# Prelude rebalanced in the modulated-linear plus GRU kernel: load order, engine assignment of set-up work, per-gate weight splitting, residual add moved to VectorE

A Trainium2 kernel in raw Bass, reviewed for correctness before it was run.

## The reference

~~~python
import numpy as np
import jax
import jax.numpy as jnp
def _softmax(x, axis=-1):
    return jax.nn.softmax(x, axis=axis)
def _gelu(x):
    return jax.nn.gelu(x, approximate=True)
def _silu(x):
    return jax.nn.silu(x)
def _sigmoid(x):
    return jax.nn.sigmoid(x)
def _layernorm(x, axis=-1, eps=1e-05):
    m = jnp.mean(x, axis=axis, keepdims=True)
    v = jnp.var(x, axis=axis, keepdims=True)
    return (x - m) / jnp.sqrt(v + eps)
def _scatter_add(tgt, idx, src, axis=0):
    return tgt.at[idx].add(src)
def _segment_sum(src, seg, n):
    return jax.ops.segment_sum(src, seg, n)
kernel_name = 'mk_cond_resid_d2_seqx_r4_0b37c4'
def setup_inputs(seed: int=0):
    np.random.seed(seed)
    _w = jnp.asarray
    def _rec_inputs():
        import jax
        import jax.numpy as jnp
        _rk = jax.random.key(seed)
        x = -0.000125 + 0.9999 * jax.random.normal(jax.random.fold_in(_rk, 1), (8, 256, 256), jnp.float32)
        _lenS = 256 - jax.random.randint(jax.random.fold_in(_rk, 7), (8,), 0, max(1, 256 // 4) + 1, jnp.int32)
        _lenS2 = 256 - jax.random.randint(jax.random.fold_in(_rk, 8), (8,), 0, max(1, 256 // 4) + 1, jnp.int32)
        cond_1024 = 0.00513981 + 1.0024 * jax.random.normal(jax.random.fold_in(_rk, 11), (8, 256), jnp.float32)
        return (x, cond_1024)
    x, cond_1024 = _rec_inputs()
    def _L0_cond_setup():
        import jax, jax.numpy as jnp
        import numpy as np
        IN_FEATURES = 256
        OUT_FEATURES = 256
        BATCH = 32
        SEQ = 256
        EPS = 1e-08
        key = jax.random.key(seed)
        k1, k2, k3 = jax.random.split(key, 3)
        Efou = jax.random.normal(k1, (BATCH, SEQ, IN_FEATURES), dtype=jnp.float32)
        y = jax.random.normal(k2, (BATCH, IN_FEATURES), dtype=jnp.float32)
        weight = jax.random.normal(k3, (IN_FEATURES, OUT_FEATURES), dtype=jnp.float32)
        return {'Efou': Efou, 'y': y, 'weight': weight}
    _L0_cond_all = _L0_cond_setup()
    _L0_cond_in = {k: v for k, v in _L0_cond_all.items() if k in ('weight',)}
    del _L0_cond_all
    def _L1_cond_setup():
        import jax, jax.numpy as jnp
        import numpy as np
        B, T, C = (64, 128, 256)
        key = jax.random.key(seed)
        ks = jax.random.split(key, 17)
        s_in = 1.0 / np.sqrt(C)
        def lin(kw, kb, fan_in):
            s = 1.0 / np.sqrt(fan_in)
            W = jax.random.uniform(kw, (C, fan_in), jnp.float32, -s, s)
            b = jax.random.uniform(kb, (C,), jnp.float32, -s, s)
            return (W, b)
        Wxz, bxz = lin(ks[0], ks[1], C)
        Whz, bhz = lin(ks[2], ks[3], C)
        Wxr, bxr = lin(ks[4], ks[5], C)
        Whr, bhr = lin(ks[6], ks[7], C)
        Wxh, bxh = lin(ks[8], ks[9], C)
        Whh, bhh = lin(ks[10], ks[11], C)
        Whq, bhq = lin(ks[12], ks[13], C)
        X = jax.random.normal(ks[14], (B, T, C), jnp.float32)
        h0 = jax.random.normal(ks[15], (B, C), jnp.float32)
        return {'X': X, 'h0': h0, 'Wxz': Wxz, 'bxz': bxz, 'Whz': Whz, 'bhz': bhz, 'Wxr': Wxr, 'bxr': bxr, 'Whr': Whr, 'bhr': bhr, 'Wxh': Wxh, 'bxh': bxh, 'Whh': Whh, 'bhh': bhh, 'Whq': Whq, 'bhq': bhq}
    _L1_cond_all = _L1_cond_setup()
    _L1_cond_in = {k: v for k, v in _L1_cond_all.items() if k in ('Wxz', 'bxz', 'Whz', 'bhz', 'Wxr', 'bxr', 'Whr', 'bhr', 'Wxh', 'bxh', 'Whh', 'bhh', 'Whq', 'bhq')}
    del _L1_cond_all
    return {'x': x, 'cond_1024': cond_1024, 'L0_cond_weight': _L0_cond_in['weight'], 'L1_cond_Wxz': _L1_cond_in['Wxz'], 'L1_cond_bxz': _L1_cond_in['bxz'], 'L1_cond_Whz': _L1_cond_in['Whz'], 'L1_cond_bhz': _L1_cond_in['bhz'], 'L1_cond_Wxr': _L1_cond_in['Wxr'], 'L1_cond_bxr': _L1_cond_in['bxr'], 'L1_cond_Whr': _L1_cond_in['Whr'], 'L1_cond_bhr': _L1_cond_in['bhr'], 'L1_cond_Wxh': _L1_cond_in['Wxh'], 'L1_cond_bxh': _L1_cond_in['bxh'], 'L1_cond_Whh': _L1_cond_in['Whh'], 'L1_cond_bhh': _L1_cond_in['bhh'], 'L1_cond_Whq': _L1_cond_in['Whq'], 'L1_cond_bhq': _L1_cond_in['bhq']}
def reference(x, cond_1024, L0_cond_weight, L1_cond_Wxz, L1_cond_bxz, L1_cond_Whz, L1_cond_bhz, L1_cond_Wxr, L1_cond_bxr, L1_cond_Whr, L1_cond_bhr, L1_cond_Wxh, L1_cond_bxh, L1_cond_Whh, L1_cond_bhh, L1_cond_Whq, L1_cond_bhq):
    import jax
    import jax.numpy as jnp
    def _L0_cond_ref(Efou, y, weight):
        import jax, jax.numpy as jnp
        import numpy as np
        IN_FEATURES = 256
        OUT_FEATURES = 256
        BATCH = 32
        SEQ = 256
        EPS = 1e-08
        scale = 1.0 / np.sqrt(np.float32(weight.shape[0]))
        ys = y * scale
        d = jax.lax.rsqrt(jnp.einsum('bi,io->bo', ys * ys, weight * weight) + EPS)
        out = jnp.einsum('bsi,io->bso', Efou * ys[:, None, :], weight) * d[:, None, :]
        return out
    def _L1_cond_ref(X, h0, Wxz, bxz, Whz, bhz, Wxr, bxr, Whr, bhr, Wxh, bxh, Whh, bhh, Whq, bhq):
        import jax, jax.numpy as jnp
        import numpy as np
        B, T, C = (64, 128, 256)
        Xz = jnp.einsum('btc,hc->tbh', X, Wxz) + bxz
        Xr = jnp.einsum('btc,hc->tbh', X, Wxr) + bxr
        Xh = jnp.einsum('btc,hc->tbh', X, Wxh) + bxh
        def step(H, xs):
            xz, xr, xh = xs
            Z = jax.nn.sigmoid(xz + H @ Whz.T + bhz)
            R = jax.nn.sigmoid(xr + H @ Whr.T + bhr)
            H_tilda = jnp.tanh(xh + R * H @ Whh.T + bhh)
            H_new = Z * H + (1.0 - Z) * H_tilda
            Y = H_new @ Whq.T + bhq
            return (H_new, Y)
        _, Ys = jax.lax.scan(step, h0, (Xz, Xr, Xh))
        return jnp.transpose(Ys, (1, 0, 2))
    x = x + _L0_cond_ref(x, cond_1024, L0_cond_weight)
    x = x + _L1_cond_ref(x, cond_1024, L1_cond_Wxz, L1_cond_bxz, L1_cond_Whz, L1_cond_bhz, L1_cond_Wxr, L1_cond_bxr, L1_cond_Whr, L1_cond_bhr, L1_cond_Wxh, L1_cond_bxh, L1_cond_Whh, L1_cond_bhh, L1_cond_Whq, L1_cond_bhq)
    return x
_drawn_inputs = setup_inputs
def setup_inputs(seed=0):
    import zlib
    import numpy as np
    out = dict(_drawn_inputs(seed))
    spreads = {}
    factors = {'L1_cond_bxz': 25.497,
     'L1_cond_Whz': 3.857,
     'L1_cond_bhz': 27.414,
     'L1_cond_Wxr': 21.502,
     'L1_cond_bxr': 64.0,
     'L1_cond_Whr': 50.116,
     'L1_cond_bhr': 64.0,
     'L1_cond_bxh': 5.111,
     'L1_cond_bhh': 5.653}
    for name, (base, spread) in spreads.items():
        noise = np.random.default_rng([zlib.crc32(name.encode()), seed]).standard_normal(out[name].shape)
        drawn = base * np.exp(spread * noise) if base else spread * noise
        out[name] = jnp.asarray(drawn.astype(out[name].dtype))
    for name, factor in factors.items():
        out[name] = (out[name] * factor).astype(out[name].dtype)
    return out
~~~

## The kernel before

This version passed the check below.

~~~python
import concourse.bass as bass
from concourse import mybir
from contextlib import ExitStack
def modulated_linear_then_gru(
    nc: bass.Bass,
    x_cm: bass.AP,
    cond_cm: bass.AP,
    w_mod_cm: bass.AP,
    w_in_cm: bass.AP,
    w_rec_cm: bass.AP,
    w_out_cm: bass.AP,
    gate_bias: bass.AP,
    z_bias: bass.AP,
    out_bias: bass.AP,
    out: bass.AP,
):
    fp32 = mybir.dt.float32
    bf16 = mybir.dt.bfloat16
    ALU = mybir.AluOpType
    ACT = mybir.ActivationFunctionType
    P = 128
    KC = x_cm.shape[1]
    C = P * KC
    B = cond_cm.shape[2]
    T = x_cm.shape[2] // B
    BLOCK = 16
    BC = BLOCK * B
    SLOTS = 2 * BLOCK
    NB = T // BLOCK
    GROUPS = 4
    GC = T * B // GROUPS
    PARTS = 3
    Z_GROUPS = PARTS + 1
    R, Z, G = 0, 1, 2
    EPS = 1e-8
    SCALE = float(C) ** -0.5
    ctx = ExitStack()
    with ctx:
        def sb(name, shape, dt=fp32):
            return ctx.enter_context(nc.sbuf_tensor(name, shape, dt))
        def pb(name):
            return ctx.enter_context(nc.psum_tensor(name, [P, 512], fp32))
        def sem(name):
            return ctx.enter_context(nc.semaphore(name))
        x = sb("x", [P, KC, T * B])
        x1 = sb("x1", [P, KC, T * B])
        cond = sb("cond", [P, KC, B])
        w_mod = sb("w_mod", [P, KC, C])
        w_in = sb("w_in", [P, 3, KC, C])
        w_out = sb("w_out", [P, KC, C])
        w_rec = sb("w_rec", [P, 3, KC, C])
        w_rec_rest = sb("w_rec_rest", [P, 3, KC, C])
        w_part = [sb(f"w_part{i}", [P, 3, KC, C], bf16) for i in range(PARTS)]
        bq = sb("bq", [P, KC])
        bias_rows = sb("bias_rows", [2, 2, C])
        ones = sb("ones", [2, 1])
        gate_bias_cm = sb("gate_bias_cm", [P, 2, KC])
        bias_wide = sb("bias_wide", [P, KC, 2, BC])
        z_bx_bh = sb("z_bx_bh", [P, 2, KC])
        bias_z = sb("bias_z", [P, KC])
        z_in = sb("z_in", [P, 2, KC, BLOCK, B])
        ys = sb("ys", [P, KC, B])
        ys_sq = sb("ys_sq", [P, KC, B])
        w_mod_sq = sb("w_mod_sq", [P, KC, C])
        d_sq = sb("d_sq", [P, KC, B])
        minus_half = sb("minus_half", [P, KC, B])
        d = sb("d", [P, KC, B])
        xs = sb("xs", [P, KC, T, B])
        lin = sb("lin", [P, KC, T, B])
        PART = 3 * B
        hidden = sb("hidden", [P, KC, SLOTS, 2 * PART])
        hidden_parts = sb("hidden_parts", [P, KC, SLOTS, PARTS, B])
        r_hidden = sb("r_hidden", [P, KC, PARTS, B])
        z_pre = sb("z_pre", [P, KC, B])
        scan_mul = sb("scan_mul", [P, KC, PART])
        result = sb("result", [P, 2, KC, BC])
        hidden_bf = hidden[:, :, :, :].bitcast(bf16)
        hidden_parts_bf = hidden_parts[:, :, :, :, :].rearrange("p k s g b -> p k s (g b)").bitcast(bf16)
        r_hidden_bf = r_hidden[:, :, :, :].rearrange("p k g b -> p k (g b)").bitcast(bf16)
        every_chunk = slice(0, KC)
        def h_scanned(k, slot):
            return hidden[:, k, slot, 2:PART:3]
        def h_scanned_high(k, slot):
            return hidden_bf[:, k, slot, 5:2 * PART:6]
        def h_word(k, slot, part=0):
            return hidden_parts[:, k, slot, part, :]
        def h_parts(k, slot, lo, hi):
            return hidden_parts_bf[:, k, slot, 2 * B * lo + 1:2 * B * hi:2]
        def rh_parts(k, lo, hi):
            return r_hidden_bf[:, k, 2 * B * lo + 1:2 * B * hi:2]
        chunk_bank = [[pb(f"chunk_bank{p}{k}") for k in range(KC)] for p in range(2)]
        z_bank = pb("z_bank")
        z_rec_bank = pb("z_rec_bank")
        y_bank = pb("y_bank")
        r_bank = pb("r_bank")
        r_gate = [bank[:, KC * BC:KC * BC + B] for bank in (r_bank, z_bank)]
        lin_bank = chunk_bank
        def pre(parity, gate, m, lo, hi):
            if gate == Z:
                return z_bank[:, m * BC + lo * B:m * BC + hi * B]
            at = 0 if gate == R else BC
            return chunk_bank[parity][m][:, at + lo * B:at + hi * B]
        ld_cond, ld_wmod, ld_bias, ld_bq = sem("ld_cond"), sem("ld_wmod"), sem("ld_bias"), sem("ld_bq")
        ld_zbias = sem("ld_zbias")
        ld_x = [sem(f"ld_x{i}") for i in range(GROUPS)]
        ld_win, ld_wrec, ld_wout = sem("ld_win"), sem("ld_wrec"), sem("ld_wout")
        dve_step = sem("dve_step")
        ys_ready = sem("ys_ready")
        wsq_ready = sem("wsq_ready")
        dsq_ready = sem("dsq_ready")
        d_sq_ready = sem("d_sq_ready")
        exponent_ready = sem("exponent_ready")
        d_ready = sem("d_ready")
        bias_ready = sem("bias_ready")
        bias_summed = sem("bias_summed")
        wide_ready = sem("wide_ready")
        gates_seeded = sem("gates_seeded")
        in0_ready = sem("in0_ready")
        part_ready = sem("part_ready")
        rest_ready = sem("rest_ready")
        z_ready = sem("z_ready")
        xs_ready = sem("xs_ready")
        linp_ready = sem("linp_ready")
        lin_ready = sem("lin_ready")
        x1_ready = sem("x1_ready")
        y_ready = sem("y_ready")
        res_ready = sem("res_ready")
        stored = [sem(f"stored{q}") for q in range(2)]
        pre_r = [sem(f"pre_r{k}") for k in range(KC)]
        z_seeded = sem("z_seeded")
        rec_z = sem("rec_z")
        pre_g = [sem(f"pre_g{k}") for k in range(KC)]
        r_ready = [sem(f"r_ready{k}") for k in range(KC)]
        g_ready = [sem(f"g_ready{k}") for k in range(KC)]
        rh_ready = [sem(f"rh_ready{k}") for k in range(KC)]
        rh_rest = [sem(f"rh_rest{k}") for k in range(KC)]
        rh_rest2 = [sem(f"rh_rest2{k}") for k in range(KC)]
        pre_z = sem("pre_z")
        h_ready = [sem(f"h_ready{k}") for k in range(KC)]
        h_packed = sem("h_packed")
        h_rest = [sem(f"h_rest{k}") for k in range(KC)]
        h_rest2 = [sem(f"h_rest2{k}") for k in range(KC)]
        block = ctx.enter_context(nc.Block())
        @block.sync
        def _(sp):
            sp.dma_start(cond[:, :, :], cond_cm).then_inc(ld_cond, 16)
            for q in range(2):
                sp.sem_inc(stored[q], 16)
            for k in range(KC):
                sp.sem_inc(g_ready[k], 1)
            sp.dma_start(x[:, :, 0:GC], x_cm[:, :, 0:GC]).then_inc(ld_x[0], 16)
            sp.dma_start(w_rec[:, :, :, :], w_rec_cm).then_inc(ld_wrec, 16)
            for i in range(1, GROUPS):
                at = slice(i * GC, (i + 1) * GC)
                sp.dma_start(x[:, :, at], x_cm[:, :, at]).then_inc(ld_x[i], 16)
                if i == 1:
                    sp.dma_start(w_out[:, :, :], w_out_cm).then_inc(ld_wout, 16)
                if i == 2:
                    sp.dma_start(w_in[:, :, :, :], w_in_cm).then_inc(ld_win, 16)
            for n in range(NB):
                sp.wait_ge(res_ready, (n + 1) * KC)
                sp.dma_start(out[:, :, (n + 1) * BC:(n + 2) * BC], result[:, n % 2, :, :]).then_inc(stored[n % 2], 16)
            for q in range(2):
                sp.wait_ge(stored[q], 16 + 16 * (NB // 2))
        @block.gpsimd
        def _(pool):
            nc.gpsimd.memset(minus_half[:, :, :], -0.5).then_inc(exponent_ready, 1)
            pool.wait_ge(exponent_ready, 1)
            pool.wait_ge(d_sq_ready, 1)
            nc.gpsimd.tensor_tensor(d[:, :, :], d_sq[:, :, :], minus_half[:, :, :], ALU.pow).then_inc(d_ready, 1)
            pool.wait_ge(bias_ready, 2)
            for gate in range(2):
                wide = nc.gpsimd.tensor_copy(bias_wide[:, :, gate, :],
                                             gate_bias_cm[:, gate, :].unsqueeze(2).to_broadcast([P, KC, BC]))
            wide.then_inc(wide_ready, 1)
            for i in range(GROUPS):
                pool.wait_ge(lin_ready, i + 1)
                for k in range(KC):
                    add = nc.gpsimd.tensor_tensor(
                        x1[:, k, i * GC:(i + 1) * GC],
                        lin[:, k, :, :].rearrange("p t b -> p (t b)")[:, i * GC:(i + 1) * GC],
                        x[:, k, i * GC:(i + 1) * GC], ALU.add)
                add.then_inc(x1_ready, 1)
        @block.scalar
        def _(act):
            act.dma_start(w_mod[:, :, :], w_mod_cm).then_inc(ld_wmod, 16)
            act.dma_start(bias_rows[:, :, :], gate_bias[0:2, :, :]).then_inc(ld_bias, 16)
            act.dma_start(z_bx_bh[:, :, :], z_bias).then_inc(ld_zbias, 16)
            act.dma_start(bq[:, :], out_bias).then_inc(ld_bq, 16)
            act.wait_ge(ld_wrec, 16)
            nc.scalar.activation(w_part[0][:, :, :, :], w_rec[:, :, :, :], ACT.Copy).then_inc(part_ready, 1)
            act.wait_ge(rest_ready, 1)
            nc.scalar.activation(w_part[1][:, :, :, :], w_rec_rest[:, :, :, :], ACT.Copy).then_inc(part_ready, 1)
            def seed_z(parity, j):
                nc.scalar.activation(
                    z_rec_bank[:, 0:KC * Z_GROUPS * B].rearrange("p (m g b) -> p m g b", m=KC, g=Z_GROUPS)[:, :, PARTS, :],
                    z_in[:, parity, :, j, :], ACT.Copy).then_inc(z_seeded, 1)
            def seed_gate(parity, gate, k):
                nc.scalar.activation(chunk_bank[parity][k][:, gate * BC:(gate + 1) * BC], bias_wide[:, k, gate, :],
                                     ACT.Copy).then_inc(gates_seeded, 1)
            act.wait_ge(wide_ready, 1)
            act.wait_ge(lin_ready, 3)
            for i in range(2 * KC):
                seed_gate(0, i // KC, i % KC)
            act.wait_ge(z_seeded, 1)
            for t in range(T):
                p, j, n = t // BLOCK % 2, t % BLOCK, t // BLOCK
                for k in range(KC):
                    act.wait_ge(pre_r[k], t + 1)
                    nc.scalar.activation(r_gate[k], pre(p, R, k, j, j + 1), ACT.Sigmoid).then_inc(r_ready[k], 1)
                act.wait_ge(pre_z, t + 1)
                nc.scalar.activation(scan_mul[:, :, 2::3], z_pre[:, :, :], ACT.Sigmoid, scale=-1.0)
                for k in range(KC):
                    act.wait_ge(pre_g[k], t + 1)
                    nc.scalar.activation(hidden[:, k, (t - 1) % SLOTS, 3:3 + PART:3], pre(p, G, k, j, j + 1),
                                         ACT.Tanh).then_inc(g_ready[k], 1)
                if t + 1 < T:
                    seed_z((t + 1) // BLOCK % 2, (t + 1) % BLOCK)
                if n + 1 < NB and j in (4, 5, 6, 7):
                    if j == 4:
                        act.wait_ge(lin_ready, GROUPS)
                    seed_gate(1 - p, (j - 4) // KC, j % KC)
        @block.vector
        def _(dve):
            done = [0]
            def own(ins):
                done[0] += 1
                ins.then_inc(dve_step, 1)
                dve.wait_ge(dve_step, done[0])
            def split_h(slot, t1):
                for k in range(KC):
                    dve.wait_ge(h_ready[k], t1)
                    nc.vector.tensor_tensor(h_word(k, slot, 1), h_scanned(k, slot), h_scanned_high(k, slot), ALU.subtract
                                            ).then_inc(h_rest[k], 1)
                for k in range(KC):
                    dve.wait_ge(h_rest[k], t1)
                    nc.vector.tensor_tensor(h_word(k, slot, 2), h_word(k, slot, 1), h_parts(k, slot, 1, 2), ALU.subtract
                                            ).then_inc(h_rest2[k], 1)
                nc.vector.tensor_copy(h_word(every_chunk, slot), h_scanned(every_chunk, slot)).then_inc(h_packed, 1)
                nc.vector.tensor_copy(hidden[:, :, slot, 4:4 + PART:3], h_scanned(every_chunk, slot))
            dve.wait_ge(ld_cond, 16)
            own(nc.vector.tensor_scalar(ys[:, :, :], cond[:, :, :], SCALE, None, ALU.mult))
            nc.vector.tensor_tensor(ys_sq[:, :, :], ys[:, :, :], ys[:, :, :], ALU.mult).then_inc(ys_ready, 1)
            dve.wait_ge(ld_wmod, 16)
            nc.vector.tensor_tensor(w_mod_sq[:, :, :], w_mod[:, :, :], w_mod[:, :, :], ALU.mult).then_inc(wsq_ready, 1)
            def scale_x(i):
                dve.wait_ge(ld_x[i], 16)
                steps = slice(i * T // GROUPS, (i + 1) * T // GROUPS)
                for k in range(KC):
                    mul = nc.vector.tensor_tensor(
                        xs[:, k, steps, :], x[:, k, i * GC:(i + 1) * GC].rearrange("p (t b) -> p t b", b=B),
                        ys[:, k, :].unsqueeze(1).to_broadcast([P, T // GROUPS, B]), ALU.mult)
                mul.then_inc(xs_ready, 1)
            def modulate(i):
                dve.wait_ge(linp_ready, i + 1)
                steps = slice(i * T // GROUPS, (i + 1) * T // GROUPS)
                for k in range(KC):
                    mul = nc.vector.tensor_tensor(
                        lin[:, k, steps, :], lin_bank[i % 2][k][:, :].rearrange("p (t b) -> p t b", b=B),
                        d[:, k, :].unsqueeze(1).to_broadcast([P, T // GROUPS, B]), ALU.mult)
                mul.then_inc(lin_ready, 1)
            def take_z(parity, m):
                nc.vector.tensor_scalar(z_in[:, parity, m, :, :].rearrange("p s b -> p (s b)"),
                                        z_bank[:, m * BC:(m + 1) * BC], bias_z[:, m:m + 1], None, ALU.add)
            scale_x(0)
            dve.wait_ge(dsq_ready, 1)
            nc.vector.tensor_scalar(d_sq[:, :, :], z_rec_bank[:, 0:KC * B].rearrange("p (k b) -> p k b", k=KC),
                                    EPS, None, ALU.add).then_inc(d_sq_ready, 1)
            for k in range(KC):
                nc.vector.tensor_copy(h_scanned(k, SLOTS - 1), cond[:, k, :]).then_inc(h_ready[k], 1)
            split_h(SLOTS - 1, 1)
            nc.vector.memset(scan_mul[:, :, 0::3], 0.0)
            nc.vector.memset(scan_mul[:, :, 1::3], -1.0)
            nc.vector.memset(ones[:, :], 1.0).then_inc(bias_ready, 1)
            scale_x(1)
            dve.wait_ge(part_ready, 1)
            nc.vector.tensor_tensor(w_rec_rest[:, :, :, :], w_rec[:, :, :, :], w_part[0][:, :, :, :],
                                    ALU.subtract).then_inc(rest_ready, 1)
            dve.wait_ge(d_ready, 1)
            modulate(0)
            scale_x(2)
            modulate(1)
            scale_x(3)
            dve.wait_ge(bias_summed, 1)
            nc.vector.tensor_copy(gate_bias_cm[:, :, :], z_rec_bank[:, KC * B:KC * B + 2 * KC]
                                  .rearrange("p (g k) -> p g k", g=2)).then_inc(bias_ready, 1)
            dve.wait_ge(part_ready, 2)
            nc.vector.tensor_tensor(w_part[2][:, :, :, :], w_rec_rest[:, :, :, :], w_part[1][:, :, :, :],
                                    ALU.subtract).then_inc(rest_ready, 1)
            modulate(2)
            dve.wait_ge(ld_zbias, 16)
            own(nc.vector.tensor_tensor(bias_z[:, :], z_bx_bh[:, 0, :], z_bx_bh[:, 1, :], ALU.add))
            modulate(3)
            dve.wait_ge(in0_ready, 1)
            for m in range(KC):
                take_z(0, m)
            for m in range(KC):
                at = (m * Z_GROUPS + PARTS) * B
                seed = nc.vector.tensor_scalar(z_rec_bank[:, at:at + B], z_bank[:, m * BC:m * BC + B],
                                               bias_z[:, m:m + 1], None, ALU.add)
            seed.then_inc(z_seeded, 1)
            dve.wait_ge(ld_bq, 16)
            def finish(n, k):
                if k == 0:
                    dve.wait_ge(y_ready, n + 1)
                    dve.wait_ge(stored[n % 2], 16 + 16 * (n // 2))
                nc.vector.scalar_tensor_tensor(
                    out=result[:, n % 2, k, :], in0=y_bank[:, k * BC:(k + 1) * BC], scalar=bq[:, k:k + 1],
                    in1=x1[:, k, n * BC:(n + 1) * BC], op0=ALU.add, op1=ALU.add).then_inc(res_ready, 1)
            for t in range(T):
                p, j, n = t // BLOCK % 2, t % BLOCK, t // BLOCK
                before = (t - 1) % SLOTS
                for k in range(KC):
                    dve.wait_ge(r_ready[k], t + 1)
                    nc.vector.tensor_tensor(r_hidden[:, k, 0, :], r_gate[k], h_scanned(k, before),
                                            ALU.mult).then_inc(rh_ready[k], 1)
                for k in range(KC):
                    dve.wait_ge(rh_ready[k], t + 1)
                    nc.vector.tensor_tensor(r_hidden[:, k, 1, :], r_hidden[:, k, 0, :], rh_parts(k, 0, 1),
                                            ALU.subtract).then_inc(rh_rest[k], 1)
                for k in range(KC):
                    dve.wait_ge(rh_rest[k], t + 1)
                    nc.vector.tensor_tensor(r_hidden[:, k, 2, :], r_hidden[:, k, 1, :], rh_parts(k, 1, 2),
                                            ALU.subtract).then_inc(rh_rest2[k], 1)
                dve.wait_ge(rec_z, t + 1)
                nc.vector.tensor_reduce(
                    z_pre[:, :, :], z_rec_bank[:, 0:KC * Z_GROUPS * B].rearrange(
                        "p (m g b) -> p m b g", m=KC, g=Z_GROUPS),
                    axis=mybir.AxisListType.X, op=ALU.add).then_inc(pre_z, 1)
                if n > 0 and j in (4, 5):
                    finish(n - 1, j - 4)
                if n + 1 < NB and j in (8, 9):
                    if j == 8:
                        dve.wait_ge(z_ready, n + 1)
                    take_z(1 - p, j - 8)
                for k in range(KC):
                    dve.wait_ge(g_ready[k], t + 2)
                    nc.vector.tensor_tensor_scan(hidden[:, k, t % SLOTS, 0:PART], scan_mul[:, k, :],
                                                 hidden[:, k, before, 2:2 + PART], 0.0, ALU.mult, ALU.add
                                                 ).then_inc(h_ready[k], 1)
                split_h(t % SLOTS, t + 2)
            for k in range(KC):
                finish(NB - 1, k)
        @block.tensor
        def _(pe):
            def product(cols, w, m, moving, first):
                for k in range(KC):
                    mm = nc.tensor.matmul(cols, w[:, k, m * P:(m + 1) * P], moving(k),
                                          start=(first and k == 0), stop=True, skip_group_check=True)
                return mm
            def in_tile(n, parity, gate, m, k):
                first = k == 0 and gate == Z and m == 0
                return nc.tensor.matmul(pre(parity, gate, m, 0, BLOCK), w_in[:, gate, k, m * P:(m + 1) * P],
                                        x1[:, k, n * BC:(n + 1) * BC],
                                        start=first, stop=True, skip_group_check=True)
            def out_tile(parity, m, k):
                return nc.tensor.matmul(y_bank[:, m * BC:(m + 1) * BC], w_out[:, k, m * P:(m + 1) * P],
                                        h_word(k, slice(parity * BLOCK, (parity + 1) * BLOCK)),
                                        start=(m == 0 and k == 0), stop=True, skip_group_check=True)
            def bulk(n, j):
                p = n % 2
                m, k = j % 4 // KC, j % KC
                if j < 4:
                    if n > 0:
                        mm = out_tile(1 - p, m, k)
                        if j == 3:
                            mm.then_inc(y_ready, 1)
                elif n + 1 < NB:
                    if j == 8:
                        pe.wait_ge(gates_seeded, 2 * KC * (n + 2))
                    if j == 4:
                        pe.wait_ge(x1_ready, 1 + (n + 1) * GROUPS // NB)
                    mm = in_tile(n + 1, 1 - p, (Z, R, G)[j // 4 - 1], m, k)
                    if j == 7:
                        mm.then_inc(z_ready, 1)
            def rec(cols, gate, m, k, wp, moving, first=False):
                return nc.tensor.matmul(cols, w_part[wp][:, gate, k, m * P:(m + 1) * P], moving,
                                        start=first, stop=True, skip_group_check=True)
            pe.wait_ge(ys_ready, 1)
            pe.wait_ge(wsq_ready, 1)
            for m in range(KC):
                mm = product(z_rec_bank[:, m * B:(m + 1) * B], w_mod_sq, m, lambda k: ys_sq[:, k, :], m == 0)
            mm.then_inc(dsq_ready, 1)
            pe.wait_ge(ld_bias, 16)
            pe.wait_ge(bias_ready, 1)
            for gate in range(2):
                for k in range(KC):
                    at = KC * B + gate * KC + k
                    mm = nc.tensor.matmul(z_rec_bank[:, at:at + 1], bias_rows[:, gate, k * P:(k + 1) * P], ones[:, :],
                                          start=False, stop=True, skip_group_check=True)
            mm.then_inc(bias_summed, 1)
            pe.wait_ge(ld_wmod, 16)
            for i in range(GROUPS):
                pe.wait_ge(xs_ready, i + 1)
                if i >= 2:
                    pe.wait_ge(lin_ready, i - 1)
                for m in range(KC):
                    mm = product(lin_bank[i % 2][m][:, :], w_mod, m,
                                 lambda k: xs[:, k, i * T // GROUPS:(i + 1) * T // GROUPS, :]
                                 .rearrange("p t b -> p (t b)"), True)
                mm.then_inc(linp_ready, 1)
            pe.wait_ge(ld_win, 16)
            pe.wait_ge(lin_ready, 3)
            pe.wait_ge(x1_ready, 1)
            for gate in (Z, R, G):
                if gate == R:
                    pe.wait_ge(gates_seeded, 2 * KC)
                for m in range(KC):
                    for k in range(KC):
                        mm = in_tile(0, 0, gate, m, k)
                if gate == Z:
                    mm.then_inc(in0_ready, 1)
            pe.wait_ge(rest_ready, 2)
            def gate_products(gate, t, p, j, parts, ready, bank1_read, rest, rest2, done):
                def products(m, k, w_parts, part):
                    for wp in range(w_parts):
                        mm = rec(pre(p, gate, m, j, j + 1), gate, m, k, wp, parts(k, part, part + 1))
                    return mm
                pe.wait_ge(ready[0], t + 1)
                products(0, 0, 3, 0)
                pe.wait_ge(bank1_read, t + 1)
                products(1, 0, 3, 0)
                pe.wait_ge(ready[1], t + 1)
                products(0, 1, 3, 0)
                products(1, 1, 3, 0)
                for k in range(KC):
                    pe.wait_ge(rest[k], t + 1)
                    products(0, k, 2, 1)
                pe.wait_ge(rest2[0], t + 1)
                products(0, 0, 1, 2)
                products(1, 0, 2, 1)
                pe.wait_ge(rest2[1], t + 1)
                products(0, 1, 1, 2).then_inc(done[0], 1)
                products(1, 1, 2, 1)
                products(1, 0, 1, 2)
                products(1, 1, 1, 2).then_inc(done[1], 1)
            for t in range(T):
                p, j, n = t // BLOCK % 2, t % BLOCK, t // BLOCK
                before = (t - 1) % SLOTS
                gate_products(R, t, p, j, lambda k, lo, hi: h_parts(k, before, lo, hi) if lo else h_scanned_high(k, before),
                              h_ready, g_ready[1], h_rest, h_rest2, pre_r)
                pe.wait_ge(z_seeded, t + 1)
                pe.wait_ge(h_packed, t + 1)
                for m in range(KC):
                    for k in range(KC):
                        for wp in range(PARTS):
                            mm = rec(z_rec_bank[:, m * Z_GROUPS * B:(m * Z_GROUPS + PARTS) * B], Z, m, k, wp,
                                     h_parts(k, before, 0, PARTS), m == 0 and k == 0 and wp == 0)
                mm.then_inc(rec_z, 1)
                gate_products(G, t, p, j, rh_parts, rh_ready, r_ready[1], rh_rest, rh_rest2, pre_g)
                bulk(n, j)
            pe.wait_ge(h_packed, T + 1)
            pe.wait_ge(res_ready, KC * (NB - 1))
            for m in range(KC):
                for k in range(KC):
                    mm = out_tile(1, m, k)
            mm.then_inc(y_ready, 1)
def kernel(**inputs):
    import numpy as np
    import concourse.bacc as bacc
    from concourse.bass_utils import run_bass_kernel_spmd
    def channel_major(a):
        return np.ascontiguousarray(np.asarray(a).T.reshape(-1, 128, a.shape[0]).transpose(1, 0, 2))
    x = np.asarray(inputs["x"])
    nb, nt, nch = x.shape
    w = {g: (inputs[f"L1_cond_Wx{g}"], inputs[f"L1_cond_Wh{g}"]) for g in "rzh"}
    gate_bias = np.zeros((96, 2, nch), x.dtype)
    for i, g in enumerate("rh"):
        for row in (0, 32, 64):
            gate_bias[row, i] = inputs[f"L1_cond_bx{g}"]
            gate_bias[row + 1, i] = inputs[f"L1_cond_bh{g}"]
    arrays = {
        "x_cm": channel_major(x.transpose(1, 0, 2).reshape(nt * nb, nch)),
        "cond_cm": channel_major(inputs["cond_1024"]),
        "w_mod_cm": channel_major(np.asarray(inputs["L0_cond_weight"]).T),
        "w_in_cm": np.ascontiguousarray(np.stack([channel_major(w[g][0]) for g in "rzh"], 1)),
        "w_rec_cm": np.ascontiguousarray(np.stack([channel_major(w[g][1]) for g in "rzh"], 1)),
        "w_out_cm": channel_major(inputs["L1_cond_Whq"]),
        "gate_bias": gate_bias,
        "z_bias": np.ascontiguousarray(np.stack(
            [inputs[f"L1_cond_b{a}z"].reshape(-1, 128).T for a in "xh"], 1)),
        "out_bias": np.ascontiguousarray(np.asarray(inputs["L1_cond_bhq"]).reshape(-1, 128).T),
    }
    nc = bacc.Bacc("TRN2", target_bir_lowering=False, num_devices=1)
    args = [nc.dram_tensor(k, a.shape, mybir.dt.from_np(a.dtype), kind="ExternalInput").ap() for k, a in arrays.items()]
    out = nc.dram_tensor("out_cm", (128, nch // 128, (nt + 16) * nb), mybir.dt.from_np(x.dtype), kind="ExternalOutput").ap()
    modulated_linear_then_gru(nc, *args, out)
    got = run_bass_kernel_spmd(nc, [arrays], core_ids=[0]).results[0]["out_cm"]
    return np.ascontiguousarray(got[:, :, 16 * nb:].reshape(128, nch // 128, nt, nb).transpose(3, 2, 1, 0).reshape(nb, nt, nch))
~~~

## The change

The change shortens the work before the recurrence starts. Loads are re-queued by when they are needed, the constant memsets go to GpSimd, and a dummy Sigmoid loads ScalarE's table early. The three-way bf16 split of the recurrent weights runs gate by gate, so ScalarE and VectorE overlap. The residual add `x1` moves to VectorE, with the first quarter in the prelude and one block at a time inside the scan. The artificial first increment of `g_ready` is dropped and its waits are shifted by one.

~~~diff
--- before.py
+++ after.py
@@ -31,8 +31,9 @@
     GC = T * B // GROUPS
     PARTS = 3
     Z_GROUPS = PARTS + 1
     R, Z, G = 0, 1, 2
+    GATE_ORDER = (R, Z, G)
     EPS = 1e-8
     SCALE = float(C) ** -0.5
     ctx = ExitStack()
     with ctx:
@@ -53,8 +54,9 @@
         w_part = [sb(f"w_part{i}", [P, 3, KC, C], bf16) for i in range(PARTS)]
         bq = sb("bq", [P, KC])
         bias_rows = sb("bias_rows", [2, 2, C])
         ones = sb("ones", [2, 1])
+        table_warm = sb("table_warm", [2, 1])
         gate_bias_cm = sb("gate_bias_cm", [P, 2, KC])
         bias_wide = sb("bias_wide", [P, KC, 2, BC])
         z_bx_bh = sb("z_bx_bh", [P, 2, KC])
         bias_z = sb("bias_z", [P, KC])
@@ -110,8 +112,10 @@
         dsq_ready = sem("dsq_ready")
         d_sq_ready = sem("d_sq_ready")
         exponent_ready = sem("exponent_ready")
         d_ready = sem("d_ready")
+        ones_ready = sem("ones_ready")
+        scan_set = sem("scan_set")
         bias_ready = sem("bias_ready")
         bias_summed = sem("bias_summed")
         wide_ready = sem("wide_ready")
         gates_seeded = sem("gates_seeded")
@@ -142,56 +146,54 @@
         h_rest2 = [sem(f"h_rest2{k}") for k in range(KC)]
         block = ctx.enter_context(nc.Block())
         @block.sync
         def _(sp):
-            sp.dma_start(cond[:, :, :], cond_cm).then_inc(ld_cond, 16)
+            def load_x(i):
+                at = slice(i * GC, (i + 1) * GC)
+                sp.dma_start(x[:, :, at], x_cm[:, :, at]).then_inc(ld_x[i], 16)
+            load_x(0)
+            load_x(1)
+            sp.dma_start(w_rec[:, :, :, :], w_rec_cm).then_inc(ld_wrec, 16)
+            load_x(2)
+            load_x(3)
+            sp.dma_start(w_in[:, :, :, :], w_in_cm).then_inc(ld_win, 16)
+            sp.dma_start(w_out[:, :, :], w_out_cm).then_inc(ld_wout, 16)
             for q in range(2):
                 sp.sem_inc(stored[q], 16)
-            for k in range(KC):
-                sp.sem_inc(g_ready[k], 1)
-            sp.dma_start(x[:, :, 0:GC], x_cm[:, :, 0:GC]).then_inc(ld_x[0], 16)
-            sp.dma_start(w_rec[:, :, :, :], w_rec_cm).then_inc(ld_wrec, 16)
-            for i in range(1, GROUPS):
-                at = slice(i * GC, (i + 1) * GC)
-                sp.dma_start(x[:, :, at], x_cm[:, :, at]).then_inc(ld_x[i], 16)
-                if i == 1:
-                    sp.dma_start(w_out[:, :, :], w_out_cm).then_inc(ld_wout, 16)
-                if i == 2:
-                    sp.dma_start(w_in[:, :, :, :], w_in_cm).then_inc(ld_win, 16)
             for n in range(NB):
                 sp.wait_ge(res_ready, (n + 1) * KC)
                 sp.dma_start(out[:, :, (n + 1) * BC:(n + 2) * BC], result[:, n % 2, :, :]).then_inc(stored[n % 2], 16)
             for q in range(2):
                 sp.wait_ge(stored[q], 16 + 16 * (NB // 2))
         @block.gpsimd
         def _(pool):
+            nc.gpsimd.memset(ones[:, :], 1.0).then_inc(ones_ready, 1)
             nc.gpsimd.memset(minus_half[:, :, :], -0.5).then_inc(exponent_ready, 1)
+            nc.gpsimd.memset(scan_mul[:, :, 0::3], 0.0)
+            nc.gpsimd.memset(scan_mul[:, :, 1::3], -1.0).then_inc(scan_set, 1)
             pool.wait_ge(exponent_ready, 1)
             pool.wait_ge(d_sq_ready, 1)
             nc.gpsimd.tensor_tensor(d[:, :, :], d_sq[:, :, :], minus_half[:, :, :], ALU.pow).then_inc(d_ready, 1)
-            pool.wait_ge(bias_ready, 2)
+            pool.wait_ge(bias_ready, 1)
             for gate in range(2):
                 wide = nc.gpsimd.tensor_copy(bias_wide[:, :, gate, :],
                                              gate_bias_cm[:, gate, :].unsqueeze(2).to_broadcast([P, KC, BC]))
             wide.then_inc(wide_ready, 1)
-            for i in range(GROUPS):
-                pool.wait_ge(lin_ready, i + 1)
-                for k in range(KC):
-                    add = nc.gpsimd.tensor_tensor(
-                        x1[:, k, i * GC:(i + 1) * GC],
-                        lin[:, k, :, :].rearrange("p t b -> p (t b)")[:, i * GC:(i + 1) * GC],
-                        x[:, k, i * GC:(i + 1) * GC], ALU.add)
-                add.then_inc(x1_ready, 1)
         @block.scalar
         def _(act):
+            act.dma_start(cond[:, :, :], cond_cm).then_inc(ld_cond, 16)
             act.dma_start(w_mod[:, :, :], w_mod_cm).then_inc(ld_wmod, 16)
             act.dma_start(bias_rows[:, :, :], gate_bias[0:2, :, :]).then_inc(ld_bias, 16)
             act.dma_start(z_bx_bh[:, :, :], z_bias).then_inc(ld_zbias, 16)
             act.dma_start(bq[:, :], out_bias).then_inc(ld_bq, 16)
+            act.wait_ge(ones_ready, 1)
+            nc.scalar.activation(table_warm[:, :], ones[:, :], ACT.Sigmoid)
             act.wait_ge(ld_wrec, 16)
-            nc.scalar.activation(w_part[0][:, :, :, :], w_rec[:, :, :, :], ACT.Copy).then_inc(part_ready, 1)
-            act.wait_ge(rest_ready, 1)
-            nc.scalar.activation(w_part[1][:, :, :, :], w_rec_rest[:, :, :, :], ACT.Copy).then_inc(part_ready, 1)
+            for gate in GATE_ORDER:
+                nc.scalar.activation(w_part[0][:, gate, :, :], w_rec[:, gate, :, :], ACT.Copy).then_inc(part_ready, 1)
+            for i, gate in enumerate(GATE_ORDER):
+                act.wait_ge(rest_ready, i + 1)
+                nc.scalar.activation(w_part[1][:, gate, :, :], w_rec_rest[:, gate, :, :], ACT.Copy).then_inc(part_ready, 1)
             def seed_z(parity, j):
                 nc.scalar.activation(
                     z_rec_bank[:, 0:KC * Z_GROUPS * B].rearrange("p (m g b) -> p m g b", m=KC, g=Z_GROUPS)[:, :, PARTS, :],
                     z_in[:, parity, :, j, :], ACT.Copy).then_inc(z_seeded, 1)
@@ -240,10 +242,8 @@
                 nc.vector.tensor_copy(hidden[:, :, slot, 4:4 + PART:3], h_scanned(every_chunk, slot))
             dve.wait_ge(ld_cond, 16)
             own(nc.vector.tensor_scalar(ys[:, :, :], cond[:, :, :], SCALE, None, ALU.mult))
             nc.vector.tensor_tensor(ys_sq[:, :, :], ys[:, :, :], ys[:, :, :], ALU.mult).then_inc(ys_ready, 1)
-            dve.wait_ge(ld_wmod, 16)
-            nc.vector.tensor_tensor(w_mod_sq[:, :, :], w_mod[:, :, :], w_mod[:, :, :], ALU.mult).then_inc(wsq_ready, 1)
             def scale_x(i):
                 dve.wait_ge(ld_x[i], 16)
                 steps = slice(i * T // GROUPS, (i + 1) * T // GROUPS)
                 for k in range(KC):
@@ -261,46 +261,64 @@
                 mul.then_inc(lin_ready, 1)
             def take_z(parity, m):
                 nc.vector.tensor_scalar(z_in[:, parity, m, :, :].rearrange("p s b -> p (s b)"),
                                         z_bank[:, m * BC:(m + 1) * BC], bias_z[:, m:m + 1], None, ALU.add)
+            def add_x(k, cols):
+                return nc.vector.tensor_tensor(x1[:, k, cols], lin[:, k, :, :].rearrange("p t b -> p (t b)")[:, cols],
+                                               x[:, k, cols], ALU.add)
+            def first_rest(i):
+                gate = GATE_ORDER[i]
+                dve.wait_ge(part_ready, i + 1)
+                nc.vector.tensor_tensor(w_rec_rest[:, gate, :, :], w_rec[:, gate, :, :], w_part[0][:, gate, :, :],
+                                        ALU.subtract).then_inc(rest_ready, 1)
+            def second_rest(i):
+                gate = GATE_ORDER[i]
+                dve.wait_ge(part_ready, 3 + i + 1)
+                nc.vector.tensor_tensor(w_part[2][:, gate, :, :], w_rec_rest[:, gate, :, :], w_part[1][:, gate, :, :],
+                                        ALU.subtract).then_inc(rest_ready, 1)
+            for k in range(KC):
+                nc.vector.tensor_copy(h_scanned(k, SLOTS - 1), cond[:, k, :]).then_inc(h_ready[k], 1)
+            split_h(SLOTS - 1, 1)
+            dve.wait_ge(ld_wmod, 16)
+            nc.vector.tensor_tensor(w_mod_sq[:, :, :], w_mod[:, :, :], w_mod[:, :, :], ALU.mult).then_inc(wsq_ready, 1)
             scale_x(0)
             dve.wait_ge(dsq_ready, 1)
             nc.vector.tensor_scalar(d_sq[:, :, :], z_rec_bank[:, 0:KC * B].rearrange("p (k b) -> p k b", k=KC),
                                     EPS, None, ALU.add).then_inc(d_sq_ready, 1)
-            for k in range(KC):
-                nc.vector.tensor_copy(h_scanned(k, SLOTS - 1), cond[:, k, :]).then_inc(h_ready[k], 1)
-            split_h(SLOTS - 1, 1)
-            nc.vector.memset(scan_mul[:, :, 0::3], 0.0)
-            nc.vector.memset(scan_mul[:, :, 1::3], -1.0)
-            nc.vector.memset(ones[:, :], 1.0).then_inc(bias_ready, 1)
+            dve.wait_ge(bias_summed, 1)
+            nc.vector.tensor_copy(gate_bias_cm[:, :, :], z_rec_bank[:, KC * B:KC * B + 2 * KC]
+                                  .rearrange("p (g k) -> p g k", g=2)).then_inc(bias_ready, 1)
+            dve.wait_ge(ld_zbias, 16)
+            own(nc.vector.tensor_tensor(bias_z[:, :], z_bx_bh[:, 0, :], z_bx_bh[:, 1, :], ALU.add))
             scale_x(1)
-            dve.wait_ge(part_ready, 1)
-            nc.vector.tensor_tensor(w_rec_rest[:, :, :, :], w_rec[:, :, :, :], w_part[0][:, :, :, :],
-                                    ALU.subtract).then_inc(rest_ready, 1)
+            first_rest(0)
+            first_rest(1)
             dve.wait_ge(d_ready, 1)
             modulate(0)
             scale_x(2)
+            first_rest(2)
+            dve.wait_ge(lin_ready, 1)
+            for k in range(KC):
+                add = add_x(k, slice(0, GC))
+            add.then_inc(x1_ready, 1)
             modulate(1)
             scale_x(3)
-            dve.wait_ge(bias_summed, 1)
-            nc.vector.tensor_copy(gate_bias_cm[:, :, :], z_rec_bank[:, KC * B:KC * B + 2 * KC]
-                                  .rearrange("p (g k) -> p g k", g=2)).then_inc(bias_ready, 1)
-            dve.wait_ge(part_ready, 2)
-            nc.vector.tensor_tensor(w_part[2][:, :, :, :], w_rec_rest[:, :, :, :], w_part[1][:, :, :, :],
-                                    ALU.subtract).then_inc(rest_ready, 1)
+            second_rest(0)
+            second_rest(1)
             modulate(2)
-            dve.wait_ge(ld_zbias, 16)
-            own(nc.vector.tensor_tensor(bias_z[:, :], z_bx_bh[:, 0, :], z_bx_bh[:, 1, :], ALU.add))
+            second_rest(2)
             modulate(3)
             dve.wait_ge(in0_ready, 1)
-            for m in range(KC):
-                take_z(0, m)
             for m in range(KC):
                 at = (m * Z_GROUPS + PARTS) * B
                 seed = nc.vector.tensor_scalar(z_rec_bank[:, at:at + B], z_bank[:, m * BC:m * BC + B],
                                                bias_z[:, m:m + 1], None, ALU.add)
             seed.then_inc(z_seeded, 1)
+            for m in range(KC):
+                take_z(0, m)
             dve.wait_ge(ld_bq, 16)
+            dve.wait_ge(lin_ready, GROUPS)
+            dve.wait_ge(scan_set, 1)
             def finish(n, k):
                 if k == 0:
                     dve.wait_ge(y_ready, n + 1)
                     dve.wait_ge(stored[n % 2], 16 + 16 * (n // 2))
@@ -332,10 +350,12 @@
                 if n + 1 < NB and j in (8, 9):
                     if j == 8:
                         dve.wait_ge(z_ready, n + 1)
                     take_z(1 - p, j - 8)
-                for k in range(KC):
-                    dve.wait_ge(g_ready[k], t + 2)
+                if j in (12, 13) and NB // GROUPS <= n + 2 < NB:
+                    add_x(j - 12, slice((n + 2) * BC, (n + 3) * BC)).then_inc(x1_ready, 1)
+                for k in range(KC):
+                    dve.wait_ge(g_ready[k], t + 1)
                     nc.vector.tensor_tensor_scan(hidden[:, k, t % SLOTS, 0:PART], scan_mul[:, k, :],
                                                  hidden[:, k, before, 2:2 + PART], 0.0, ALU.mult, ALU.add
                                                  ).then_inc(h_ready[k], 1)
                 split_h(t % SLOTS, t + 2)
@@ -368,9 +388,9 @@
                 elif n + 1 < NB:
                     if j == 8:
                         pe.wait_ge(gates_seeded, 2 * KC * (n + 2))
                     if j == 4:
-                        pe.wait_ge(x1_ready, 1 + (n + 1) * GROUPS // NB)
+                        pe.wait_ge(x1_ready, 1 + KC * max(0, n + 2 - NB // GROUPS))
                     mm = in_tile(n + 1, 1 - p, (Z, R, G)[j // 4 - 1], m, k)
                     if j == 7:
                         mm.then_inc(z_ready, 1)
             def rec(cols, gate, m, k, wp, moving, first=False):
@@ -381,9 +401,9 @@
             for m in range(KC):
                 mm = product(z_rec_bank[:, m * B:(m + 1) * B], w_mod_sq, m, lambda k: ys_sq[:, k, :], m == 0)
             mm.then_inc(dsq_ready, 1)
             pe.wait_ge(ld_bias, 16)
-            pe.wait_ge(bias_ready, 1)
+            pe.wait_ge(ones_ready, 1)
             for gate in range(2):
                 for k in range(KC):
                     at = KC * B + gate * KC + k
                     mm = nc.tensor.matmul(z_rec_bank[:, at:at + 1], bias_rows[:, gate, k * P:(k + 1) * P], ones[:, :],
@@ -409,17 +429,18 @@
                     for k in range(KC):
                         mm = in_tile(0, 0, gate, m, k)
                 if gate == Z:
                     mm.then_inc(in0_ready, 1)
-            pe.wait_ge(rest_ready, 2)
+            pe.wait_ge(rest_ready, 6)
             def gate_products(gate, t, p, j, parts, ready, bank1_read, rest, rest2, done):
                 def products(m, k, w_parts, part):
                     for wp in range(w_parts):
                         mm = rec(pre(p, gate, m, j, j + 1), gate, m, k, wp, parts(k, part, part + 1))
                     return mm
                 pe.wait_ge(ready[0], t + 1)
                 products(0, 0, 3, 0)
-                pe.wait_ge(bank1_read, t + 1)
+                if bank1_read[1]:
+                    pe.wait_ge(*bank1_read)
                 products(1, 0, 3, 0)
                 pe.wait_ge(ready[1], t + 1)
                 products(0, 1, 3, 0)
                 products(1, 1, 3, 0)
@@ -437,18 +458,18 @@
             for t in range(T):
                 p, j, n = t // BLOCK % 2, t % BLOCK, t // BLOCK
                 before = (t - 1) % SLOTS
                 gate_products(R, t, p, j, lambda k, lo, hi: h_parts(k, before, lo, hi) if lo else h_scanned_high(k, before),
-                              h_ready, g_ready[1], h_rest, h_rest2, pre_r)
+                              h_ready, (g_ready[1], t), h_rest, h_rest2, pre_r)
                 pe.wait_ge(z_seeded, t + 1)
                 pe.wait_ge(h_packed, t + 1)
                 for m in range(KC):
                     for k in range(KC):
                         for wp in range(PARTS):
                             mm = rec(z_rec_bank[:, m * Z_GROUPS * B:(m * Z_GROUPS + PARTS) * B], Z, m, k, wp,
                                      h_parts(k, before, 0, PARTS), m == 0 and k == 0 and wp == 0)
                 mm.then_inc(rec_z, 1)
-                gate_products(G, t, p, j, rh_parts, rh_ready, r_ready[1], rh_rest, rh_rest2, pre_g)
+                gate_products(G, t, p, j, rh_parts, rh_ready, (r_ready[1], t + 1), rh_rest, rh_rest2, pre_g)
                 bulk(n, j)
             pe.wait_ge(h_packed, T + 1)
             pe.wait_ge(res_ready, KC * (NB - 1))
             for m in range(KC):
~~~

## The check

The check is the build for the chip, then a run in the instruction-level simulator with its race detector on. The run must end, and the outputs must be finite and agree with the reference within bounds. The ways it can end:

A. it passes
B. a data race: two accesses to the same memory (SBUF, PSUM or DRAM) that nothing orders, a PSUM bank conflict among them
C. a semaphore race: a wait that different increments can meet, or an increment or clear that is not ordered with a wait and can change what the wait sees
D. deadlock or hang: instructions wait on each other for ever, whether the build finds the cycle, the simulator stops, or the run times out
E. NaN or inf turns up in an output or on the way
F. wrong values: finite, but they differ from the reference by more than the check allows
G. a read of memory that was never written or still holds another tile's data, or an access out of bounds
H. the build refuses the kernel: no space, an operand or instruction that the hardware rules do not allow, or a check of the builder such as low-precision accumulation
I. the chip stops the program with an error

## The review, before the run

Sizes: KC=2, B=8, T=256, BC=128, NB=16, GC=512.

**1. `z_rec_bank` in the prelude (least trusted).** PE writes columns 0:16 and increments `dsq_ready`. VectorE then reads those columns into `d_sq`. PE next writes columns 16:20 of the same bank with the bias matmuls.
- The old guard was `pe.wait_ge(bias_ready, 1)`. VectorE raised it on the `ones` memset, which followed the `d_sq` read in program order, so it also ordered the bank.
- The new guard is `pe.wait_ge(ones_ready, 1)`, raised by GpSimd's first instruction. `ld_bias` is a DMA.
- Neither depends on VectorE's read, and VectorE still has `scale_x(0)` to run before it. The columns are disjoint but the bank and partitions are shared.
- The Trainium skill's PSUM page says that a TensorE write against a VectorE read in one bank and quadrant collides even at disjoint columns.
- The loop's `bank1_read` wait separates disjoint columns of one bank, so the kernel is otherwise built to bank granularity.

**2. `z_bank` at t=0.** `r_gate[1]` is `z_bank[:, 256:264]`. The old code ran `take_z(0, m)` before the seeds that raise `z_seeded`; now the seeds come first.
- ScalarE passes `act.wait_ge(z_seeded, 1)`, then waits `pre_r[1] >= 1` and writes `r_gate[1]`.
- PE reaches `pre_r` through `rest_ready` 6, `gates_seeded` and the first `h_*` values, all independent of `take_z`.
- ScalarE's write and VectorE's read of `z_bank[:, 0:256]` are therefore unordered.
- The `z_in` data itself is safe: `seed_z` follows `pre_z >= 1`, which VectorE raises after `take_z`.

**3. `w_out`.** No engine ever waits on `ld_wout`.
- Before, the `w_out` load preceded `w_in` on the sync queue, so queue order behind `pe.wait_ge(ld_win, 16)` could cover it.
- Now `w_out` is issued after `w_in`, and the next DMA on that queue is the first output store.
- PE first reads `w_out` at t=16 in `out_tile`. No wait reached by then covers that load. It has surely landed by then, but nothing orders it.

**Counts that close**
- `g_ready`: one increment per step. VectorE waits t+1 and PE waits t, skipped at 0. This matches the old waits minus the removed offset.
- `part_ready`: 1–3 for part 0 and 4–6 for part 1. `first_rest(i)` waits i+1 and `second_rest(i)` waits 4+i.
- `rest_ready`: six increments from VectorE in order. ScalarE waits 1, 2, 3 and PE waits 6.
- `x1_ready`: 1 for blocks 0–3, then 2 per block. Block n+1 needs 1+2·max(0, n−2), which equals the wait. Block 4 is added at n=2, j=12–13 and needed at n=3. The last add is block 15 at n=13.
- `bias_ready` has one increment and one wait of 1. `stored` is still primed before any output store.

**Safe orderings**
- `scan_mul`: GpSimd's memsets precede `scan_set`. VectorE waits on it before the loop, and ScalarE's stride-3 write follows `pre_z`.
- `x1` reads `lin` after `lin_ready` 1, or `lin_ready` 4 for the loop's adds.
- `w_rec_rest` is read back by VectorE only after the ScalarE handshake.
- `ones` is covered by `ones_ready` for both PE and ScalarE. `table_warm` is never read.

**Deadlock.** The VectorE prelude waits on `dsq_ready`, `bias_summed`, `part_ready`, `d_ready`, `linp_ready` and `in0_ready` in turn. Each producer depends only on earlier VectorE work, on loads or on GpSimd's memsets, which wait for nothing, so no cycle appears.

**Numerics and legality.** The arithmetic is the same, gate slices cover all of `w_part`, and the new tile is four bytes per partition. About 60 semaphores are used. Strided memsets are ordinary access patterns.

The three unordered pairs are all of one kind. They escape only if the detector judges by actual overlap in time.

Chances: A 6%, B 87%, C 2%, D 1%, E 1%, F 1%, G 1%, H 1%, I 0%.
Forecast: B

## The result

The version failed with a data race.

~~~text
PsumBankConflict: PSUM bank conflict (core 0): DVE READ(z_rec_bank) and the earlier PE WRITE(z_rec_bank) both use PSUM bank 5, partitions 0-31, and nothing orders them: the earlier instruction is PE instruction #8 and engine DVE is only synchronized with PE instructions through #4. Two engines may not access one 2048-byte PSUM bank within the same 32-partition quadrant at the same time, reads included and whether or not their bytes overlap (here partitions 0-127 on PE and 0-127 on DVE): the bank is one single-ported RAM per partition and the hardware does not arbitrate. On trn2 the NEFF runs to completion and NRT reports TRAINIUM_NC_ERROR_TYPE_PSUM_COLLISION (NRT_EXEC_COMPLETED_WITH_ERR, code 1004), a colliding read can return corrupted data and a colliding Activation or DVE write is mostly dropped; measured for every pairing of a PE write, an Activation read or write and a DVE read or write in one block, clean across quadrants and across banks. Order the two with a semaphore wait, or put them on different banks. (neuron-cc's scheduler fences such pairs, in a pass concourse does not run; Tile serializes the accesses to each PSUM bank.)
Prior Instruction I-10412 :  PE Matmult out=[dt.float32@z_rec_bank_set+19:[[512, 128], [1, 1]]] in=[dt.float32@ones_set:[[1, 2], [1, 1]], dt.float32@bias_rows_set+384:[[512, 2], [1, 128]]] start_tensor_calc=False stop_tensor_calc=True tile_size=(32, 128) tile_position=(0, 0)  update:S[bias_summed]++1
Current Instruction I-3047 : DVE TensorScalarPtr wait:S[dsq_ready]>=1 out=[dt.float32@d_sq_set:[[16, 128], [1, 16]]] in=[dt.float32@z_rec_bank_set:[[512, 128], [1, 16]], 0.00000001] op0=AluOpType.add reverse0=False op1=AluOpType.bypass reverse1=False apply_transpose=False is_tensor_scalar_addr=False is_scalar_tensor_tensor=False is_tensor_tensor_scan=False negate_second_output=False  update:S[d_sq_ready]++1
~~~

## The repair

A later version passed the same check. Against the failing version:

~~~diff
--- before.py
+++ after.py
@@ -285,7 +285,7 @@
             nc.vector.tensor_scalar(d_sq[:, :, :], z_rec_bank[:, 0:KC * B].rearrange("p (k b) -> p k b", k=KC),
                                     EPS, None, ALU.add).then_inc(d_sq_ready, 1)
             dve.wait_ge(bias_summed, 1)
-            nc.vector.tensor_copy(gate_bias_cm[:, :, :], z_rec_bank[:, KC * B:KC * B + 2 * KC]
+            nc.vector.tensor_copy(gate_bias_cm[:, :, :], r_bank[:, 0:2 * KC]
                                   .rearrange("p (g k) -> p g k", g=2)).then_inc(bias_ready, 1)
             dve.wait_ge(ld_zbias, 16)
             own(nc.vector.tensor_tensor(bias_z[:, :], z_bx_bh[:, 0, :], z_bx_bh[:, 1, :], ALU.add))
@@ -309,12 +309,12 @@
             modulate(3)
             dve.wait_ge(in0_ready, 1)
             for m in range(KC):
+                take_z(0, m)
+            for m in range(KC):
                 at = (m * Z_GROUPS + PARTS) * B
                 seed = nc.vector.tensor_scalar(z_rec_bank[:, at:at + B], z_bank[:, m * BC:m * BC + B],
                                                bias_z[:, m:m + 1], None, ALU.add)
             seed.then_inc(z_seeded, 1)
-            for m in range(KC):
-                take_z(0, m)
             dve.wait_ge(ld_bq, 16)
             dve.wait_ge(lin_ready, GROUPS)
             dve.wait_ge(scan_set, 1)
@@ -382,6 +382,8 @@
                 m, k = j % 4 // KC, j % KC
                 if j < 4:
                     if n > 0:
+                        if j == 0:
+                            pe.wait_ge(ld_wout, 16)
                         mm = out_tile(1 - p, m, k)
                         if j == 3:
                             mm.then_inc(y_ready, 1)
@@ -405,9 +407,9 @@
             pe.wait_ge(ones_ready, 1)
             for gate in range(2):
                 for k in range(KC):
-                    at = KC * B + gate * KC + k
-                    mm = nc.tensor.matmul(z_rec_bank[:, at:at + 1], bias_rows[:, gate, k * P:(k + 1) * P], ones[:, :],
-                                          start=False, stop=True, skip_group_check=True)
+                    at = gate * KC + k
+                    mm = nc.tensor.matmul(r_bank[:, at:at + 1], bias_rows[:, gate, k * P:(k + 1) * P], ones[:, :],
+                                          start=(at == 0), stop=True, skip_group_check=True)
             mm.then_inc(bias_summed, 1)
             pe.wait_ge(ld_wmod, 16)
             for i in range(GROUPS):
~~~

## Which parts matter

Each of these was run through the same check:

- only the part of the repair at lines 288 to 288 (from `nc.vector.tensor_copy(gate_bias_cm[:, :, :], z_rec_bank[:, KC * B:KC *`) of the failing version: read memory that it had not written, or went out of bounds ("RuntimeError: Attempt to read data for psum tensor r_bank (id: 8) accessed memory that's uninitialized")
- only the part of the repair at lines 408 to 410 (from `at = KC * B + gate * KC + k`) of the failing version: read memory that it had not written, or went out of bounds ("RuntimeError: Attempt to read data for psum tensor z_rec_bank (id: 6) accessed memory that's uninitialized")
- the repair without its part at lines 288 to 288 (from `nc.vector.tensor_copy(gate_bias_cm[:, :, :], z_rec_bank[:, KC * B:KC *`) of the failing version: read memory that it had not written, or went out of bounds ("RuntimeError: Attempt to read data for psum tensor z_rec_bank (id: 6) accessed memory that's uninitialized")
- the repair without its part at lines 312 to 312 (from `at = (m * Z_GROUPS + PARTS) * B`) of the failing version: read memory that it had not written, or went out of bounds ("RuntimeError: Attempt to read data for sbuf tensor z_in (id: 25) accessed memory that's uninitialized")
- the repair without its part at lines 316 to 317 (from `for m in range(KC):`) of the failing version: failed with a data race ("RaceCondition: Single-core race (core 0) / WRITE(z_in) without proper synchronization with prior op WRITE(z_in) which is DVE instruction #39, but this WRITE is only synchronized with DVE instructions through #35. / Prior Instruction I-3091 : DVE TensorScalarPtr wait:S[in0_ready]>=1 out=[dt.float32@z_in_set:[[512, 128], [1, 128]]] in=[dt.float32@z_bank_set:[[512, 128], [1, 128]], dt.float32@bias_z_set:[[2, 128], [1, 1]]] op0=AluOpType.add reverse0=False op1=AluOpType.bypass reverse1=False apply_transpose=False is_tensor_scalar_addr=False is_scalar_tensor_")
- the repair without its part at lines 385 to 385 (from `mm = out_tile(1 - p, m, k)`) of the failing version: failed with a data race ("RaceCondition: Single-core race (core 0) / READ(w_out) without proper synchronization with prior op WRITE(w_out) that updates ld_wout to 16, but this READ only waited on ld_wout >= 0. The prior op is SDMA packets on HWDGE queue of SP (qSPDynamicHW) engines 0,1,2,3,4,5,6,7,8,9,10,11,12,13,14,15 (#6 on engine 0). / Prior Instruction I-58 :  SP DMACopy out=[dt.float32@w_out_set:[[512, 128], [1, 512]]] in=[dt.float32@w_out_cm_set:[[512, 128], [1, 512]]] queue=qSPDynamicHW mode=Copy oob_is_err=True cce_op=AluOpType.bypass single_packet=False ant_dge_precooked")

## Why

The fault is a lost ordering on `z_rec_bank`. PE writes columns 0:16 of this bank with the four `product` matmuls, and the fourth increments `dsq_ready`. VectorE waits for that and reads `z_rec_bank[:, 0:KC * B]` into `d_sq`. PE goes on to write columns 16:20 of the same bank with the four bias matmuls.

In the passing version PE stood before the bias matmuls at `pe.wait_ge(bias_ready, 1)`. VectorE raised that value on its `ones` memset, which came after the `d_sq` read. The wait was there for `ones`, but it also held PE until the bank had been read.

The change moved the memset to the head of the GpSimd program and replaced the wait with `pe.wait_ge(ones_ready, 1)`. Nothing now ties the bias matmuls to VectorE's read of the bank. VectorE also runs `scale_x(0)`, which waits for a load, before its read.

The message fits this. Counting from one, PE #1 to #4 are the products and #5 to #8 the bias matmuls. The named output `z_rec_bank_set+19` is column 16 + 2 + 1, and `bias_rows_set+384` is gate 1, chunk 1, so it is the last one. VectorE's only knowledge of PE is `wait:S[dsq_ready]>=1`, hence "only synchronized with PE instructions through #4". The columns do not overlap; the bank and the partitions do.

The repair removes the conflict by moving the bias sums to `r_bank`, in the matmul (lines 408 to 410) and in the VectorE copy (line 288). This is a cure. PE writes nothing else there, and ScalarE's first write to `r_gate[0]` comes after `wide_ready`. That follows GpSimd's copy, `bias_ready` and VectorE's read of the bank.

`start=(at == 0)` goes with the move, because `r_bank` has had no earlier matmul to clear its written-bits. Leaving it out was not run.

The two halves belong together. Either one alone, or the repair without line 288, ended in a read of uninitialised PSUM. No run has only the two halves.

`pe.wait_ge(ld_wout, 16)` does not bear on the printed conflict but cures a second fault. Without it the check failed with `READ(w_out) without proper synchronization`. Formerly `w_out` was loaded ahead of `w_in` on one queue, and PE waited for `ld_win`. Now it comes after, so no wait covers PE's first reads of it.

Putting `take_z(0, m)` back ahead of the seeds also does not bear on the message. The code shows a third unordered pair in the failing version. After the seeds raise `z_seeded`, ScalarE may write `r_gate[1]`, which is `z_bank[:, 256:264]`, while `take_z` reads `z_bank[:, 0:256]`.

The runs do not settle whether the check would report this pair. Each dropped one half of the move, so `z_in` was either never filled or written twice. The repair with `take_z(0, m)` present only after the seeds was not run.

A wait `pe.wait_ge(d_sq_ready, 1)` before the bias matmuls should also order the first pair without changing banks; not run.

## On a chip

It can do harm on a chip: the Trainium skill's "PSUM — Partial Sum Buffer" says a TensorE write against a VectorE read in one bank and quadrant at the same time raises the collision error (status 1004) even at disjoint columns, and the reader mostly gets wrong data, which here could spoil `d_sq` and everything scaled by `d`. Whether four one-column matmuls overlap that short read depends on timing, and no chip run is shown.

## The review in hindsight

The review named the cause and the letter. The deciding step was to ask what the removed wait had ordered besides `ones`: "VectorE raised it on the `ones` memset, which followed the `d_sq` read in program order, so it also ordered the bank." It then treated the bank, not the columns, as the unit of conflict, which is what the message says.

Its third suspicion, `w_out`, was confirmed by the run without the `ld_wout` wait.

Its second, `z_bank` at t=0, rests on sound reading. It remains unconfirmed, because no run has `take_z(0, m)` only after the seeds once the other faults are repaired.

One real flaw: "The three unordered pairs are all of one kind." Two are PSUM bank conflicts between engines on disjoint columns. The third is a DMA write and a PE read of the same SBUF bytes. Each needs its own repair.

## What to carry to other kernels

When a wait is replaced because its producer moves to another engine, list everything that the old increment followed in its engine's program order, not only the buffer it is named after. For PSUM, check the order per bank and quadrant, even where the columns are disjoint. When loads on one queue are reordered, look for buffers that have no wait of their own and relied on the semaphore of a load issued later.
